# A change to a kernel

A Trainium2 kernel in raw Bass for eight cores. Each change is traced through the code before it is run; then its result is given, and at the end why.

## The inputs

The reference program's inputs, by name, type and shape, before any split over the cores:

~~~text
L0_attn_x: float32 [8, 2048, 1024]
L0_attn_Wq: float32 [1024, 1024]
L0_attn_Wk: float32 [1024, 1024]
L0_attn_Wv: float32 [1024, 1024]
L0_attn_Wo: float32 [1024, 1024]
L0_ffn_cn_w1: float32 [1024, 1024]
L0_ffn_cn_b1: float32 [1024]
L0_ffn_cn_w2: float32 [1024, 512]
L0_ffn_cn_b2: float32 [512]
L0_ffn_cn_w3: float32 [512, 256]
L0_ffn_cn_b3: float32 [256]
L0_ffn_cn_w4: float32 [256, 1]
L0_ffn_cn_b4: float32 [1]
L0_ffn_gc_w1: float32 [1024, 512]
L0_ffn_gc_b1: float32 [512]
L0_ffn_gc_w2: float32 [512, 256]
L0_ffn_gc_b2: float32 [256]
L0_ffn_gc_w3: float32 [256, 1]
L0_ffn_gc_b3: float32 [1]
L0_ffn_adaptive_range: float32 [1]
~~~

## The kernel

This version passes the check below. Parts that the changes do not touch are left out, as marked.

~~~python
import numpy as np
import concourse.bass as bass
import concourse.mybir as mybir
from concourse.bass_utils import run_bass_kernel_spmd
from contextlib import ExitStack
F32 = mybir.dt.float32
F16 = mybir.dt.float16
AF = mybir.ActivationFunctionType
ALU = mybir.AluOpType
AX = mybir.AxisListType
S = 2048
D = 1024
NCH = 8
NTT = 16
NKT = 16
QT = 512
NQT = 4
FT = 256
NF = S // FT
NCY = 3 * NF
NG = NCH * NQT
BATCHES = [3, 3, 3, 3, 2, 2]
LN_EPS = 1e-5
ATT_EPS = 1e-6
FILL = [[(0, 2), (2, 3), (3, 9)], [(9, 11), (11, 12), (12, 18)], [(18, 21), (21, 24), (24, 24)]]
KV = [1, 5, 10]
def build_nc():
    nc = bass.Bass("TRN2", target_bir_lowering=False)
    x_h = nc.dram_tensor("x", [S, D], F32, kind="ExternalInput")
    wqT = nc.dram_tensor("wqT", [D, D], F32, kind="ExternalInput")
    wkT = nc.dram_tensor("wkT", [D, D], F32, kind="ExternalInput")
    wvT = nc.dram_tensor("wvT", [D, D], F32, kind="ExternalInput")
    woT = nc.dram_tensor("woT", [D, D], F32, kind="ExternalInput")
    w1_h = nc.dram_tensor("w1", [D, D], F32, kind="ExternalInput")
    w2_h = nc.dram_tensor("w2", [D, 512], F32, kind="ExternalInput")
    w3_h = nc.dram_tensor("w3", [512, 256], F32, kind="ExternalInput")
    gw1_h = nc.dram_tensor("gw1", [D, 512], F32, kind="ExternalInput")
    gw2_h = nc.dram_tensor("gw2", [512, 256], F32, kind="ExternalInput")
    ident_s = nc.dram_tensor("ident", [128, 128], F32, kind="ExternalInput")
    bias_s = nc.dram_tensor("bias", [128, 20], F32, kind="ExternalInput")
    sc3_s = nc.dram_tensor("sc3", [1, 3], F32, kind="ExternalInput")
    w4gc_s = nc.dram_tensor("w4gc", [128, 4], F32, kind="ExternalInput")
    out_h = nc.dram_tensor("out", [S, D], F32, kind="ExternalOutput")
    qk_d = nc.dram_tensor("qk_d", [2 * NCH, 128, 2 * S], F16, kind="Internal")
    v_d = nc.dram_tensor("v_d", [S, D], F32, kind="Internal")
    with ExitStack() as ctx:
        def sbt(name, shape, dt=F32):
            return ctx.enter_context(nc.sbuf_tensor(name, shape, dt))
        def sem(name):
            return ctx.enter_context(nc.semaphore(name))
        A = sbt("slotA", [128, 16384])
        B = sbt("slotB", [128, 16384])
        C = sbt("slotC", [128, 16384])
# ... lines 54 to 56 left out
        wblk = [sbt("wblk0", [128, 1024]), sbt("wblk1", [128, 1024])]
        co = sbt("co", [128, 6 * FT])
        ident = sbt("identb", [128, 128])
        bias = sbt("biasb", [128, 20])
        sc3 = sbt("sc3b", [128, 3])
        w4gc = sbt("w4gcb", [128, 4])
        onesk = sbt("onesk", [128, 64])
        small = sbt("small", [128, 240])
        ps = [ctx.enter_context(nc.psum_tensor(f"sc{i}", [128, 1024], F32)) for i in range(3)]
        acc_b = ctx.enter_context(nc.psum_tensor("accp", [128, 512], F32))
        den_b = ctx.enter_context(nc.psum_tensor("denp", [128, 512], F32))
        bank = [ps[i // 2][:, (i % 2) * 512:(i % 2) * 512 + 512] for i in range(6)]
        bank += [acc_b[:, :], den_b[:, :]]
        th, ka, kb, km, al, be = (co[:, i * FT:(i + 1) * FT] for i in range(6))
        x_in = [sem(f"x_in{r}") for r in range(8)]
        const_in = sem("const_in")
# ... lines 73 to 75 left out
        gw_in = sem("gw_in")
        gw2_in = sem("gw2_in")
        wv_in = [sem(f"wv_in{i}") for i in range(4)]
        blk_in = [sem("blk_in0"), sem("blk_in1")]
        wo_in = [sem("wo_in0"), sem("wo_in1")]
        qkv_in = [sem("qkv_in0"), sem("qkv_in1")]
        v_st = [sem(f"v_st{r}") for r in range(4)]
        qk_st = [sem("qk_st0"), sem("qk_st1")]
        xre_in = [sem("xre_in0"), sem("xre_in1")]
        out_st = [sem("out_st0"), sem("out_st1")]
        ms_done = sem("ms_done")
        bn_done = sem("bn_done")
        ag_done = sem("ag_done")
        lnv = sem("lnv")
        std_done = sem("std_done")
        xnt_done = sem("xnt_done")
        axn_done = sem("axn_done")
        xtp_done = sem("xtp_done")
        xhi_done = sem("xhi_done")
        xlo_done = sem("xlo_done")
        gmm_done = sem("gmm_done")
        gact_done = sem("gact_done")
        gcoef_done = sem("gcoef_done")
        mtmp_done = sem("mtmp_done")
        mspl_done = sem("mspl_done")
        w2s_done = sem("w2s_done")
        rep_done = sem("rep_done")
        s1t_done = sem("s1t_done")
        s1_done = sem("s1_done")
        a_done = sem("a_done")
        p1c_done = sem("p1c_done")
        uv_done = sem("uv_done")
        mixt_done = sem("mixt_done")
        mix_done = sem("mix_done")
        ge_done = sem("ge_done")
        sp_done = sem("sp_done")
        c2_done = sem("c2_done")
        c3_done = sem("c3_done")
        c4_done = sem("c4_done")
        th_done = sem("th_done")
        kv_done = sem("kv_done")
        abt_done = sem("abt_done")
        ab_done = sem("ab_done")
        fin_done = sem("fin_done")
        wvh_done = sem("wvh_done")
        wvl_done = sem("wvl_done")
        vprj_done = sem("vprj_done")
        va_done = sem("va_done")
        wbh_done = sem("wbh_done")
        wbl_done = sem("wbl_done")
        prj_done = sem("prj_done")
        qkhi_done = sem("qkhi_done")
        qklo_done = sem("qklo_done")
        wos_done = sem("wos_done")
        sc_done = sem("sc_done")
        sig_done = sem("sig_done")
        av_done = sem("av_done")
        asum_done = sem("asum_done")
        raw_done = sem("raw_done")
        den_done = sem("den_done")
        rcp_done = sem("rcp_done")
        nrm_done = sem("nrm_done")
        ahi_done = sem("ahi_done")
        alo_done = sem("alo_done")
        wo_done = sem("wo_done")
        res_done = sem("res_done")
        tw_done = sem("tw_done")
        oadd_done = sem("oadd_done")
        block = ctx.enter_context(nc.Block())
        xn_hi = A16[:, 0:16384]
        xn_lo = A16[:, 16384:32768]
# ... lines 147 to 165 left out
        v_uv = [B[:, r * 4096 + 2048: r * 4096 + 4096] for r in range(2)]
        g1_hl = [B16[:, 16384:18432], B16[:, 18432:20480]]
        g2_hl = [B16[:, 20480:21504], B16[:, 21504:22528]]
        s1_hl = [B16[:, 22528:23552], B16[:, 23552:24576]]
        g3_hl = [B16[:, 24576:25088], B16[:, 25088:25600]]
        w3_hl = [B16[:, 25600:26624], B16[:, 26624:27648]]
        gring = [B[:, 13824 + r * 512: 14336 + r * 512] for r in range(3)]
        w4_hl = [B16[:, 30720:30976], B16[:, 30976:31232]]
        p1sb = [B[:, 15872:16128], B[:, 16128:16384]]
# ... lines 175 to 192 left out
        recip = co[:, 512:1024]
        cnb1, cnb2, cnb3 = bias[:, 0:8], bias[:, 8:12], bias[:, 12:14]
        gb1, gb2 = bias[:, 14:18], bias[:, 18:20]
        rstd, nmr = small[:, 0:16], small[:, 16:32]
        ab = small[:, 32:64]
# ... lines 198 to 206 left out
        def sums_upto(i):
            return (i // NKT) * 15 + max(i % NKT, 1)
        def x_tile(t):
            return bass.AP(x_h, t * 128 * 1024, [[1024, 128], [1, 1024]])
        def rows(src, kc, n):
            return bass.AP(src, kc * 128 * n, [[n, 128], [1, n]])
        def chunks(src, nk, n):
            return bass.AP(src, 0, [[n, 128], [128 * n, nk], [1, n]])
        def v_cols(i):
            return bass.AP(wvT, (i % 2) * 512 * D + (i // 2) * 512, [[D, 128], [128 * D, 4], [1, 512]])
        def qk_rows(n):
            return bass.AP(qk_d, n * 128 * 2 * S, [[2 * S, 128], [1, 2 * S]])
        def v_pair(pair):
            return bass.AP(v_d, pair * 128, [[D, 128], [128 * D, NKT], [1, 128]])
        def pair_cols(src, pair):
            return bass.AP(src, pair * 128, [[D, 128], [128 * D, 8], [1, 128]])
        def two(a):
            return a.unsqueeze(1).broadcast_to([128, 2, FT])
        def as2(a):
            return a.rearrange("p (c t) -> p c t", c=2)
        @block.sync
        def _(sp):
# ... lines 229 to 235 left out
            for t in range(4, 8):
                sp.dma_start(x_sb[t], x_tile(t)).then_inc(x_in[t], 16)
            sp.dma_start(bias[:, :], bias_s.ap()).then_inc(const_in, 16)
            sp.dma_start(sc3[:, :], bass.AP(sc3_s, 0, [[0, 128], [1, 3]])).then_inc(const_in, 16)
            sp.dma_start(w4gc[:, :], w4gc_s.ap()).then_inc(const_in, 16)
# ... lines 241 to 266 left out
            for n in range(2 * NCH):
# ... lines 268 to 279 left out
                sp.wait_ge(qklo_done, 4 * (n + 1))
                sp.dma_start(qk_rows(n), qkst[n % 2]).then_inc(qk_st[n % 2], 16)
            for r in range(4):
                sp.wait_ge(v_st[r], 16 * 8)
            for r in range(2):
                sp.wait_ge(qk_st[r], 16 * 8)
            sp.wait_ge(a_done, 24 * NF)
            for pair in range(NCH):
# ... lines 288 to 312 left out
        def _(pool):
            pool.wait_ge(xnt_done, 2)
            pool.tensor_tensor(axn, xnt[0], xnt[1], ALU.add).then_inc(axn_done, 1)
            for t in range(2, NTT):
                pool.wait_ge(xnt_done, t + 1)
                pool.wait_ge(axn_done, t - 1)
                pool.tensor_tensor(axn, axn, xnt[t % 2], ALU.add).then_inc(axn_done, 1)
        @block.tensor
        def _(pe):
            def transposes(t):
                pe.wait_ge(xnt_done, t + 1)
                if t >= 2:
                    pe.wait_ge(xlo_done, t - 1)
                for c in range(NCH):
                    tp = pe.transpose(ps[t % 2][:, c * 128:(c + 1) * 128],
                                      xnt[t % 2][:, c * 128:(c + 1) * 128], ident[:, :])
                tp.then_inc(xtp_done, 1)
            def values(h, t):
# ... lines 331 to 337 left out
                for kc in range(NCH):
                    if kc % 4 == 0 and t == 0:
                        pe.wait_ge(wvl_done, 2 * h + kc // 4 + 1)
                    ks = slice(kc * 512, (kc + 1) * 512)
# ... lines 342 to 346 left out
            def queries_keys(n):
                whi, wlo = w16[n % 3]
                pe.wait_ge(wbl_done, n + 1)
                for qt in range(NQT):
# ... lines 351 to 362 left out
                    mm.then_inc(prj_done, 1)
            def layer1(f, lo, hi):
                for u in range(lo, hi):
                    oc, m = u // 3, u % 3
                    b = bank[u % 4][:, 0:FT]
                    if f == 0 and u < 4:
                        pe.wait_ge(qklo_done, 8 * NCH - 4 + u + 1)
                    else:
                        v = 24 * f + u - 4
                        if v % 3 == 0:
                            pe.wait_ge(p1c_done, v // 3 + 1)
                        else:
                            pe.wait_ge(uv_done, 2 * (v // 3) + v % 3)
                    if u == 0:
                        pe.wait_ge(s1_done, 2 * (f + 1))
                    if f == 0:
                        pe.wait_ge(mspl_done, 24)
                    for kc in range(4):
                        if m == 0:
                            rh = s1_hl[0][:, kc * FT:(kc + 1) * FT]
                            rl = s1_hl[1][:, kc * FT:(kc + 1) * FT]
                        else:
                            c = kc + 4 if m == 1 else kc
                            rh = xhv[:, c, f * FT:(f + 1) * FT]
                            rl = xlv[:, c, f * FT:(f + 1) * FT]
                        wh = m_hi[m][kc][:, oc * 128:(oc + 1) * 128]
                        wl = m_lo[m][kc][:, oc * 128:(oc + 1) * 128]
                        pe.matmul(b, wh, rh, start=(kc == 0), stop=False)
                        pe.matmul(b, wh, rl, start=False, stop=False)
                        mm = pe.matmul(b, wl, rh, start=False, stop=(kc == 3))
                    mm.then_inc(a_done, 1)
# ... lines 394 to 414 left out
                for kc in range(8):
                    mm = pe.matmul(bank[7][:, oc:oc + 1],
                                   gw1_sb[:, kc * 512 + oc * 128: kc * 512 + (oc + 1) * 128],
                                   gcin[:, kc:kc + 1], start=(kc == 0), stop=(kc == 7))
            mm.then_inc(gmm_done, 1)
            queries_keys(2)
            pe.wait_ge(gact_done, 5)
            pe.wait_ge(gw2_in, 16)
            for oc in range(2):
                for kc in range(4):
                    mm = pe.matmul(bank[6][:, oc:oc + 1],
                                   gw2_sb[:, kc * 256 + oc * 128: kc * 256 + (oc + 1) * 128],
                                   gch1[:, kc:kc + 1], start=(kc == 0), stop=(kc == 3))
            mm.then_inc(gmm_done, 1)
            queries_keys(3)
            pe.wait_ge(gact_done, 7)
            pe.wait_ge(rep_done, 6)
            for kc in range(2):
                mm = pe.matmul(bank[7][:, 0:1], w3g_rep[:, kc * 128:(kc + 1) * 128],
                               gch2[:, kc:kc + 1], start=(kc == 0), stop=(kc == 1))
            mm.then_inc(gmm_done, 1)
            for n in range(4, 2 * NCH):
                queries_keys(n)
            layer1(0, 0, 24)
            for f in range(NF):
                for c in range(3):
                    cy = 3 * f + c
                    if cy == 0:
                        pe.wait_ge(gact_done, 8)
                        pe.wait_ge(w2s_done, 6)
                    else:
                        pe.wait_ge(th_done, cy)
                        if c == 1 and f > 0:
                            pe.wait_ge(ab_done, f)
                    for kc in range(8):
                        pe.wait_ge(sp_done, 14 * cy + 2 * (kc // 2) + 2)
                        rh = g1_hl[0][:, kc * FT:(kc + 1) * FT]
                        rl = g1_hl[1][:, kc * FT:(kc + 1) * FT]
                        for oc in range(4):
                            o = kc * 512 + oc * 128
                            b = bank[4 + oc][:, 0:FT]
                            pe.matmul(b, w2_hl[0][:, o:o + 128], rh, start=(kc == 0), stop=False)
                            pe.matmul(b, w2_hl[0][:, o:o + 128], rl, start=False, stop=False)
                            mm = pe.matmul(b, w2_hl[1][:, o:o + 128], rh, start=False, stop=(kc == 7))
                            if kc == 7:
                                mm.then_inc(c2_done, 1)
                    if f + 1 < NF:
                        layer1(f + 1, *FILL[c][0])
                    for kc in range(4):
                        pe.wait_ge(sp_done, 14 * cy + 8 + 2 * (kc // 2) + 2)
                        rh = g2_hl[0][:, kc * FT:(kc + 1) * FT]
                        rl = g2_hl[1][:, kc * FT:(kc + 1) * FT]
                        for oc in range(2):
                            o = kc * 256 + oc * 128
                            b = bank[4 + oc][:, 0:FT]
                            pe.matmul(b, w3_hl[0][:, o:o + 128], rh, start=(kc == 0), stop=False)
                            pe.matmul(b, w3_hl[0][:, o:o + 128], rl, start=False, stop=False)
                            mm = pe.matmul(b, w3_hl[1][:, o:o + 128], rh, start=False, stop=(kc == 3))
                            if kc == 3:
                                mm.then_inc(c3_done, 1)
                    if c == 0 and f > 0:
                        pe.wait_ge(kv_done, 10 * f)
                        for h in range(2):
                            hs = slice(h * 128, (h + 1) * 128)
                            pe.matmul(bank[7][:, 2 * h:2 * h + 1], km[0:1, hs], one[0:1, :],
                                      start=True, stop=True)
                            mm = pe.matmul(bank[7][:, 2 * h + 1:2 * h + 2], ka[0:1, hs], one[0:1, :],
                                           start=True, stop=True)
                        mm.then_inc(abt_done, 1)
                    if f + 1 < NF:
                        layer1(f + 1, *FILL[c][1])
                    pe.wait_ge(sp_done, 14 * (cy + 1))
                    for kc in range(2):
                        rh = g3_hl[0][:, kc * FT:(kc + 1) * FT]
                        rl = g3_hl[1][:, kc * FT:(kc + 1) * FT]
                        ws = slice(kc * 128, (kc + 1) * 128)
                        pe.matmul(bank[6][:, 0:FT], w4_hl[0][:, ws], rh, start=(kc == 0), stop=False)
                        pe.matmul(bank[6][:, 0:FT], w4_hl[0][:, ws], rl, start=False, stop=False)
                        mm = pe.matmul(bank[6][:, 0:FT], w4_hl[1][:, ws], rh, start=False, stop=(kc == 1))
                    mm.then_inc(c4_done, 1)
                    if f + 1 < NF:
                        layer1(f + 1, *FILL[c][2])
            def score_step(i):
                kt, qc, pair = i % NKT, (i // NKT) % NQT, i // 64
                q, k = q_hl[pair % 2], k_hl[pair % 2]
                b = ps[i % 3]
                if i % 64 == 0:
                    pe.wait_ge(qkv_in[pair % 2], 48 * (pair // 2 + 1))
                if i >= 3:
                    pe.wait_ge(sig_done, i - 2)
                kh, kl = slice(kt * 128, (kt + 1) * 128), slice(S + kt * 128, S + (kt + 1) * 128)
                qh, ql = slice(qc * QT, (qc + 1) * QT), slice(S + qc * QT, S + (qc + 1) * QT)
                pe.matmul(b[:, 0:512], k[0:64, kh], q[0:64, qh], start=True, stop=False)
                pe.matmul(b[:, 512:1024], k[64:128, kh], q[64:128, qh], start=True, stop=False)
                pe.matmul(b[:, 0:512], k[0:64, kl], q[0:64, qh], start=False, stop=False)
                pe.matmul(b[:, 512:1024], k[64:128, kl], q[64:128, qh], start=False, stop=False)
                pe.matmul(b[:, 0:512], k[0:64, kh], q[0:64, ql], start=False, stop=True)
                pe.matmul(b[:, 512:1024], k[64:128, kh], q[64:128, ql],
                          start=False, stop=True).then_inc(sc_done, 1)
            def value_step(i):
                kt, n, pair = i % NKT, i // NKT, i // 64
                v, w = v_sb[pair % 2], sig[i % 6]
                pe.wait_ge(sig_done, i + 1)
                if kt == 0 and n > 0:
                    pe.wait_ge(raw_done, n)
                pe.matmul(acc_b[0:64, :], v[:, kt * 128: kt * 128 + 64], w[:, 0:512],
                          start=(kt == 0), stop=(kt == NKT - 1))
                pe.matmul(acc_b[64:128, :], v[:, kt * 128 + 64: kt * 128 + 128], w[:, 512:1024],
                          start=(kt == 0), stop=(kt == NKT - 1)).then_inc(av_done, 1)
            def denominators(n):
                pe.wait_ge(asum_done, 15 * (n + 1))
                if n > 0:
                    pe.wait_ge(rcp_done, n)
                else:
                    pe.wait_ge(ab_done, NF)
                pe.matmul(den_b[0:64, :], onesk[:, :], asum[n % 2][:, 0:512], start=True, stop=True)
                pe.matmul(den_b[64:128, :], onesk[:, :], asum[n % 2][:, 512:1024],
                          start=True, stop=True).then_inc(den_done, 1)
            pe.wait_ge(th_done, NCY)
            behind = range(0)
            for n in range(NG):
                i = n * NKT
                for b, size in enumerate(BATCHES):
                    for r in range(size):
                        score_step(i + r)
                    if n == 0 and b == 0:
                        pe.wait_ge(kv_done, 10 * NF)
                        for h in range(2):
# ... lines 543 to 548 left out
                    for step in behind:
                        value_step(step)
                    if n > 0 and b == 1:
                        denominators(n - 1)
                    behind = range(i, i + size)
# ... lines 554 to 576 left out
        def _(dve):
# ... lines 578 to 580 left out
            def stats(t):
                g, r = t // 4, t % 4
                dve.wait_ge(x_in[t % 8], 16 * (t // 8 + 1))
                for h in range(2):
                    dve.bn_stats(bnst[:, r * 12 + h * 6: r * 12 + h * 6 + 6],
                                 x_sb[t % 8][:, h * 512:(h + 1) * 512]).then_inc(bn_done, 1)
                dve.wait_ge(bn_done, 2 * (t + 1))
                if g > 0 and r == 0:
                    dve.wait_ge(lnv, 7 * g)
                dve.bn_aggr(mv[:, 2 * r:2 * r + 2], bnst[:, r * 12:(r + 1) * 12]).then_inc(ag_done, 1)
# ... lines 591 to 607 left out
            def low_half(t):
                ts_ = slice(t * 128, (t + 1) * 128)
                dve.wait_ge(xhi_done, t + 1)
                dve.tensor_tensor(xlv[:, :, ts_], ps[t % 2].ap().rearrange("p (c t) -> p c t", c=NCH),
                                  xhv[:, :, ts_], ALU.subtract).then_inc(xlo_done, 1)
            def value_weights(i):
                h, ks = i // 2, slice((i % 2) * 2048, (i % 2 + 1) * 2048)
                dve.wait_ge(wvh_done, i + 1)
                dve.tensor_tensor(wv_lo[h][:, ks], wv_st[h][:, ks], wv_hi[h][:, ks],
                                  ALU.subtract).then_inc(wvl_done, 1)
# ... lines 618 to 638 left out
            def low_weights(n):
                dve.wait_ge(wbh_done, n + 1)
                dve.tensor_tensor(w16[n % 3][1], wblk[n % 2][:, :], w16[n % 3][0],
                                  ALU.subtract).then_inc(wbl_done, 1)
            def low_results(g):
                n, o = g // 4, (g % 4) * QT
                st = qkst[n % 2]
                dve.wait_ge(qkhi_done, g + 1)
                dve.tensor_tensor(st[:, S + o: S + o + QT], bank[g % 4], st[:, o:o + QT],
                                  ALU.subtract).then_inc(qklo_done, 1)
            def combine(j):
# ... lines 650 to 652 left out
                if j == 0:
                    dve.wait_ge(vprj_done, 2 * NTT)
                    dve.wait_ge(w2s_done, 2)
                    dve.wait_ge(gmm_done, 1)
                else:
                    dve.wait_ge(mspl_done, 6 * j)
                dve.tensor_copy(m_hi[0][j], wa).then_inc(mspl_done, 1)
                dve.tensor_tensor(mtmp, wc, wa, ALU.subtract if first else ALU.add).then_inc(mtmp_done, 1)
                dve.wait_ge(mspl_done, 6 * j + 1)
                dve.tensor_tensor(m_lo[0][j], wa, m_hi[0][j], ALU.subtract).then_inc(mspl_done, 1)
                dve.wait_ge(mspl_done, 6 * j + 2)
                dve.wait_ge(mtmp_done, 2 * j + 1)
                if first:
                    dve.scalar_tensor_tensor(wa, wa, -1.0, wc, ALU.mult,
                                             ALU.subtract).then_inc(mtmp_done, 1)
                else:
                    dve.tensor_tensor(wa, wc, wa, ALU.subtract).then_inc(mtmp_done, 1)
                for m, src in ((1, mtmp), (2, wa)):
                    if m == 2:
                        dve.wait_ge(mtmp_done, 2 * j + 2)
                    dve.tensor_copy(m_hi[m][j], src).then_inc(mspl_done, 1)
                    dve.wait_ge(mspl_done, 6 * j + 2 * m + 1)
                    dve.tensor_tensor(m_lo[m][j], src, m_hi[m][j], ALU.subtract).then_inc(mspl_done, 1)
            def net_tables():
                dve.wait_ge(const_in, 64)
                dve.wait_ge(gmm_done, 2)
                for kc in range(2):
                    dve.tensor_copy(w3g_rep[:, kc * 128:(kc + 1) * 128],
                                    w4gc[:, 2 + kc:3 + kc].broadcast_to([128, 128])).then_inc(rep_done, 1)
                dve.tensor_scalar(b4h, sc3[:, 0:1], 0.5, None, ALU.mult).then_inc(rep_done, 1)
                dve.tensor_scalar(gb3h, sc3[:, 1:2], 0.5, None, ALU.mult).then_inc(rep_done, 1)
                dve.tensor_scalar(coef_a, sc3[:, 2:3], 0.3, None, ALU.mult).then_inc(rep_done, 1)
                dve.tensor_scalar(coef_t, sc3[:, 2:3], 0.7, None, ALU.mult).then_inc(rep_done, 1)
            def late_weights():
                dve.wait_ge(w3_in, 16)
                dve.wait_ge(prj_done, 8 * NCH)
                dve.wait_ge(qk_st[0], 16 * NCH)
                dve.tensor_copy(w3_hl[0], w3_st).then_inc(w2s_done, 1)
                dve.wait_ge(w2s_done, 3)
# ... lines 692 to 698 left out
            def sums(f):
                fs = slice(f * FT, (f + 1) * FT)
                if f == 0:
                    dve.wait_ge(xlo_done, NTT)
                    dve.wait_ge(wbl_done, 2 * NCH)
                    dve.wait_ge(prj_done, 8 * NCH - 4)
                else:
                    dve.wait_ge(s1_done, 2 * f)
                    if f > 1:
                        dve.wait_ge(mixt_done, 12 * (f - 1))
                for h in range(2):
                    src = xhv if h == 0 else xlv
                    t4 = wblk[h].ap().rearrange("p (c t) -> p c t", c=4)
                    dve.tensor_tensor(t4[:, 0:2, :], src[:, 0:2, fs], src[:, 4:6, fs],
                                      ALU.add).then_inc(s1t_done, 1)
                    dve.tensor_tensor(t4[:, 2:4, :], src[:, 2:4, fs], src[:, 6:8, fs],
                                      ALU.subtract).then_inc(s1t_done, 1)
                dve.wait_ge(s1t_done, 5 * f + 4)
                dve.tensor_tensor(wblk[0][:, :], wblk[0][:, :], wblk[1][:, :],
                                  ALU.add).then_inc(s1t_done, 1)
                dve.wait_ge(s1t_done, 5 * f + 5)
                if f > 0:
                    dve.wait_ge(a_done, 24 * (f - 1) + 22)
                dve.tensor_copy(s1_hl[0], wblk[0][:, :]).then_inc(s1_done, 1)
                dve.wait_ge(s1_done, 2 * f + 1)
                dve.tensor_tensor(s1_hl[1], wblk[0][:, :], s1_hl[0],
                                  ALU.subtract).then_inc(s1_done, 1)
            def adds(f, lo, hi):
                for u in range(lo, hi):
                    oc, m = u // 3, u % 3
                    if m == 0:
                        continue
                    k = 8 * f + oc
                    dve.wait_ge(p1c_done, k + 1)
                    dve.wait_ge(a_done, 24 * f + u + 1)
                    dst = (u_sb if m == 1 else v_uv)[f % 2][:, oc * FT:(oc + 1) * FT]
                    if u == 1 and f == 0:
                        dve.wait_ge(mspl_done, 24)
                    if u == 1 and f == 1:
                        dve.wait_ge(gmm_done, 4)
                        dve.wait_ge(w2s_done, 4)
                    dve.tensor_tensor(dst, bank[u % 4][:, 0:FT], p1sb[k % 2],
                                      ALU.add).then_inc(uv_done, 1)
            def split(pc, dst, o):
                cy, k = pc // 7, pc % 7
                dve.wait_ge(ge_done, 14 * cy + 2 * (k + 1))
                if cy > 0:
                    if k < 4:
                        dve.wait_ge(c2_done, 4 * cy)
                    elif k < 6:
                        dve.wait_ge(c3_done, 2 * cy)
                    else:
                        dve.wait_ge(c4_done, cy)
                dve.tensor_copy(dst[0][:, o:o + 512], gring[pc % 3]).then_inc(sp_done, 1)
                dve.wait_ge(sp_done, 2 * pc + 1)
                dve.tensor_tensor(dst[1][:, o:o + 512], gring[pc % 3], dst[0][:, o:o + 512],
                                  ALU.subtract).then_inc(sp_done, 1)
            def mix(f, c, q):
                pc = 7 * (3 * f + c) + q
                u = as2(u_sb[f % 2][:, q * 512:(q + 1) * 512])
                v = as2(v_uv[f % 2][:, q * 512:(q + 1) * 512])
                dst = as2(gring[pc % 3])
                n = 12 * f + (q if c == 1 else 4 + 2 * q)
                dve.wait_ge(sp_done, 2 * (pc - 2) if q > 2 else 2 * (pc - q))
                if q == 0:
                    dve.wait_ge(kv_done, 10 * f + KV[c - 1])
                    dve.wait_ge(uv_done, 16 * (f + 1))
                if c == 1:
                    dve.tensor_tensor(dst, v, two(ka), ALU.mult).then_inc(mixt_done, 1)
                    dve.wait_ge(mixt_done, n + 1)
                    dve.tensor_tensor(dst, dst, u, ALU.add).then_inc(mix_done, 1)
                else:
                    tmp = as2(wblk[0][:, 0:512])
                    if q > 0:
                        dve.wait_ge(mix_done, 8 * f + 4 + q)
                    else:
                        dve.wait_ge(s1_done, 2 * min(f + 2, NF))
                    dve.tensor_tensor(dst, v, two(be), ALU.mult).then_inc(mixt_done, 1)
                    dve.tensor_tensor(tmp, u, two(al), ALU.mult).then_inc(mixt_done, 1)
                    dve.wait_ge(mixt_done, n + 2)
                    dve.tensor_tensor(dst, dst, tmp, ALU.add).then_inc(mix_done, 1)
            def couple(f, c):
                k = 10 * f + ([0] + KV)[c]
                dve.wait_ge(th_done, 3 * f + c + 1)
                if f == 0 and c == 0:
                    dve.wait_ge(gcoef_done, 2)
                if c == 0:
                    if f > 0:
                        dve.wait_ge(abt_done, f)
                    dve.tensor_scalar(ka, th, coef_a, coef_b, ALU.mult,
                                      ALU.add).then_inc(kv_done, 1)
                elif c == 1:
                    dve.tensor_scalar(kb, th, coef_a, coef_b, ALU.mult,
                                      ALU.add).then_inc(kv_done, 1)
                    dve.wait_ge(kv_done, k + 1)
                    dve.tensor_tensor(km, ka, kb, ALU.mult).then_inc(kv_done, 1)
                    dve.tensor_tensor(be, ka, kb, ALU.add).then_inc(kv_done, 1)
                    dve.wait_ge(kv_done, k + 2)
                    dve.tensor_scalar(al, km, -1.0, 1.0, ALU.mult,
                                      ALU.add).then_inc(kv_done, 1)
                else:
                    dve.tensor_scalar(kb, th, coef_a, coef_b, ALU.mult,
                                      ALU.add).then_inc(kv_done, 1)
# ... lines 802 to 811 left out
            for n in range(2 * NCH):
                for qt in range(NQT):
                    if n == 2 * NCH - 1 and qt == 1:
                        sums(0)
                    low_results(4 * n + qt)
                    if qt == 0 and n + 2 < 2 * NCH:
                        low_weights(n + 2)
                if n in (1, 2, 3, 4):
# ... lines 820 to 828 left out
            dve.tensor_scalar(coef_b, coef_b, 0.1, None, ALU.add).then_inc(gcoef_done, 1)
            dve.wait_ge(qk_st[1], 16 * NCH)
            for q in range(4):
                split(q, g1_hl, q * 512)
            sums(1)
            for f in range(NF):
                for c in range(3):
                    pc = 7 * (3 * f + c)
                    more = f + 1 < NF
                    split(pc + 4, g2_hl, 0)
                    split(pc + 5, g2_hl, 512)
                    if more:
                        adds(f + 1, *FILL[c][0])
                    split(pc + 6, g3_hl, 0)
                    if more:
                        adds(f + 1, *FILL[c][1])
                    if c < 2:
                        lo, hi = FILL[c][2]
                        couple(f, c)
                        mix(f, c + 1, 0)
                        mix(f, c + 1, 1)
                        if more:
                            adds(f + 1, lo, (lo + hi) // 2)
                        split(pc + 7, g1_hl, 0)
                        mix(f, c + 1, 2)
                        split(pc + 8, g1_hl, 512)
                        if more:
                            adds(f + 1, (lo + hi) // 2, hi)
                        mix(f, c + 1, 3)
                        split(pc + 9, g1_hl, 1024)
                        split(pc + 10, g1_hl, 1536)
                    else:
                        if more:
                            for q in range(4):
                                split(pc + 7 + q, g1_hl, q * 512)
                        couple(f, c)
                        if f + 2 < NF:
                            sums(f + 2)
            def scale_tables():
                dve.wait_ge(ab_done, NF)
                dve.tensor_tensor(s_x, abv[:, :, 0], rstd, ALU.mult).then_inc(fin_done, 1)
                dve.tensor_tensor(s_t, abv[:, :, 1], rstd, ALU.mult).then_inc(fin_done, 1)
                dve.tensor_tensor(b_p, abv[:, :, 0], abv[:, :, 1], ALU.add).then_inc(fin_done, 1)
                dve.tensor_tensor(b_m, abv[:, :, 0], abv[:, :, 1], ALU.subtract).then_inc(fin_done, 1)
                dve.wait_ge(fin_done, 4)
                dve.tensor_scalar(s_x, s_x, 1.0, None, ALU.add).then_inc(fin_done, 1)
                dve.tensor_scalar(s_tn, s_t, -1.0, None, ALU.mult).then_inc(fin_done, 1)
                dve.tensor_tensor(b_p, b_p, nmr, ALU.mult).then_inc(fin_done, 1)
                dve.tensor_tensor(b_m, b_m, nmr, ALU.mult).then_inc(fin_done, 1)
            def split_wo(kc):
                ks = slice(kc * 1024, (kc + 1) * 1024)
                dve.wait_ge(wo_in[kc % 2], 16 * (kc // 2 + 1))
                dve.tensor_copy(wo_hi[:, ks], xre[kc % 2]).then_inc(wos_done, 1)
                dve.wait_ge(wos_done, 2 * kc + 1)
                dve.tensor_tensor(wo_lo[:, ks], xre[kc % 2], wo_hi[:, ks],
                                  ALU.subtract).then_inc(wos_done, 1)
            def normalise(n):
                dve.wait_ge(den_done, n + 1)
                dve.reciprocal(recip, den_b[:, :]).then_inc(rcp_done, 1)
                dve.wait_ge(rcp_done, n + 1)
                dve.wait_ge(raw_done, n + 1)
                dve.tensor_tensor(recip, raw, recip, ALU.mult).then_inc(nrm_done, 1)
                o = (n // NQT) * S + (n % NQT) * QT
                dve.wait_ge(nrm_done, n + 1)
                dve.tensor_copy(at_hi[:, o:o + QT], recip).then_inc(ahi_done, 1)
                dve.wait_ge(ahi_done, n + 1)
                dve.tensor_tensor(at_lo[:, o:o + QT], recip, at_hi[:, o:o + QT],
                                  ALU.subtract).then_inc(alo_done, 1)
            for n in range(NG):
                acc = asum[n % 2]
                for kt in range(1, NKT):
                    i = n * NKT + kt
                    dve.wait_ge(sig_done, i + 1)
                    if kt == 1:
                        if n > 1:
                            dve.wait_ge(den_done, n - 1)
                        dve.scalar_tensor_tensor(acc, sig[(i - 1) % 6], ATT_EPS / 128.0, sig[i % 6],
                                                 ALU.add, ALU.add).then_inc(asum_done, 1)
                    else:
                        dve.wait_ge(asum_done, n * 15 + kt - 1)
                        dve.tensor_tensor(acc, acc, sig[i % 6], ALU.add).then_inc(asum_done, 1)
                    if kt == 3 and n > 0:
                        normalise(n - 1)
                if n == 0:
# ... lines 913 to 916 left out
            for t in range(NTT):
                r = t % 2
                dve.wait_ge(res_done, 2 * (t + 1))
                for k, (dst, src, s) in enumerate(((0, 2, s_t), (3, 1, s_t), (1, 3, s_tn), (2, 0, s_tn))):
                    dve.scalar_tensor_tensor(rest[r][:, dst * 256:(dst + 1) * 256],
                                             xre[r][:, src * 256:(src + 1) * 256], s[:, t:t + 1],
                                             rest[r][:, dst * 256:(dst + 1) * 256],
                                             ALU.mult, ALU.add).then_inc(tw_done, 1)
                dve.wait_ge(tw_done, 4 * (t + 1))
# ... lines 926 to 930 left out
        def _(act):
            def normal(t):
                act.wait_ge(x_in[t % 8], 16 * (t // 8 + 1))
                act.wait_ge(lnv, 7 * (t // 4 + 1))
                if t >= 2:
                    act.wait_ge(xtp_done, t - 1)
                    act.wait_ge(axn_done, max(t - 2, 1))
                act.activation(xnt[t % 2], x_sb[t % 8], AF.Identity, bias=nmr[:, t:t + 1],
                               scale=rstd[:, t:t + 1]).then_inc(xnt_done, 1)
            def high_half(t):
                ts_ = slice(t * 128, (t + 1) * 128)
                act.wait_ge(xtp_done, t + 1)
                act.copy(xhv[:, :, ts_],
                         ps[t % 2].ap().rearrange("p (c t) -> p c t", c=NCH)).then_inc(xhi_done, 1)
            def deviations(g):
                act.wait_ge(lnv, 7 * g + 1)
                act.activation(std, ve, AF.Sqrt).then_inc(std_done, 1)
            def value_weights(i):
                h, ks = i // 2, slice((i % 2) * 2048, (i % 2 + 1) * 2048)
                act.wait_ge(wv_in[i], 16)
                act.copy(wv_hi[h][:, ks], wv_st[h][:, ks]).then_inc(wvh_done, 1)
            def values_out(i):
                act.wait_ge(vprj_done, i + 1)
                if i >= 4:
                    act.wait_ge(v_st[i % 4], 16 * (i // 4))
                act.copy(vst[i % 4], bank[4 + i % 4]).then_inc(va_done, 1)
            def high_weights(n):
                act.wait_ge(blk_in[n % 2], 16 * (n // 2 + 1))
                if n >= 3:
                    act.wait_ge(prj_done, 4 * (n - 2))
                act.copy(w16[n % 3][0], wblk[n % 2][:, :]).then_inc(wbh_done, 1)
            def high_results(g):
                n, o = g // 4, (g % 4) * QT
                act.wait_ge(prj_done, g + 1)
                if g % 4 == 0:
                    if n >= 2:
                        act.wait_ge(qk_st[n % 2], 16 * (n // 2))
                    elif n == 0:
                        for r in range(4):
                            act.wait_ge(v_st[r], 16 * 8)
                act.copy(qkst[n % 2][:, o:o + QT], bank[g % 4]).then_inc(qkhi_done, 1)
# ... lines 972 to 976 left out
            value_weights(1)
            for t in range(NTT):
                if t + 2 < NTT:
                    if t % 4 == 2:
                        deviations((t + 2) // 4)
                    normal(t + 2)
                if t + 1 < NTT:
                    high_half(t + 1)
                if t in (10, 11):
                    value_weights(t - 8)
                values_out(t)
            high_weights(0)
            for t in range(NTT):
                values_out(NTT + t)
                if t == 0:
                    high_weights(1)
            def p1_copies(f, lo, hi):
                for u in range(lo, hi):
                    if u % 3 == 0:
                        k = 8 * f + u // 3
                        act.wait_ge(a_done, 24 * f + u + 1)
                        if k >= 2:
                            act.wait_ge(uv_done, 2 * (k - 1))
                        act.copy(p1sb[k % 2], bank[u % 4][:, 0:FT]).then_inc(p1c_done, 1)
            def gelu_pair(cy, k):
                pc = 7 * cy + k
                f, c = cy // 3, cy % 3
                for e in range(2):
                    dst = gring[pc % 3][:, e * FT:(e + 1) * FT]
                    if k < 4:
                        oc = 2 * k + e
                        if c == 0:
                            act.wait_ge(uv_done, 2 * (8 * f + oc) + 1)
                            src = u_sb[f % 2][:, oc * FT:(oc + 1) * FT]
                            if pc >= 3:
                                act.wait_ge(sp_done, 2 * (pc - 2))
                        else:
                            act.wait_ge(mix_done, 8 * f + 4 * (c - 1) + k + 1)
                            src = dst
                        b = cnb1[:, oc:oc + 1]
                    elif k < 6:
                        oc = 2 * (k - 4) + e
                        act.wait_ge(c2_done, 4 * cy + oc + 1)
                        act.wait_ge(sp_done, 2 * (pc - 2))
                        src, b = bank[4 + oc][:, 0:FT], cnb2[:, oc:oc + 1]
                    else:
                        act.wait_ge(c3_done, 2 * cy + e + 1)
                        act.wait_ge(sp_done, 2 * (pc - 2))
                        src, b = bank[4 + e][:, 0:FT], cnb3[:, e:e + 1]
                    act.activation(dst, src, AF.Gelu, bias=b).then_inc(ge_done, 1)
            def ab_copy(f):
                act.wait_ge(abt_done, f + 1)
                act.copy(ab[:, 4 * f:4 * f + 4], bank[7][:, 0:4]).then_inc(ab_done, 1)
            act.wait_ge(const_in, 64)
            for n in range(2 * NCH):
                for qt in range(NQT):
                    high_results(4 * n + qt)
                    if qt == 0 and n + 2 < 2 * NCH:
                        high_weights(n + 2)
                if n == 0:
                    act.wait_ge(gmm_done, 1)
                    act.copy(gcin, bank[6][:, 0:8]).then_inc(gact_done, 1)
                elif n == 1:
                    act.wait_ge(gmm_done, 2)
                    for oc in range(4):
                        act.activation(gch1[:, oc:oc + 1], bank[7][:, oc:oc + 1], AF.Gelu,
                                       bias=gb1[:, oc:oc + 1]).then_inc(gact_done, 1)
                elif n == 2:
                    act.wait_ge(gmm_done, 3)
                    for oc in range(2):
                        act.activation(gch2[:, oc:oc + 1], bank[6][:, oc:oc + 1], AF.Gelu,
                                       bias=gb2[:, oc:oc + 1]).then_inc(gact_done, 1)
                elif n == 3:
                    act.wait_ge(gmm_done, 4)
                    act.wait_ge(rep_done, 6)
                    act.activation(thg, bank[7][:, 0:1], AF.Tanh, bias=gb3h,
                                   scale=0.5).then_inc(gact_done, 1)
            act.wait_ge(qk_st[0], 16 * NCH)
            p1_copies(0, 0, 24)
            for k in range(4):
                gelu_pair(0, k)
            for f in range(NF):
                for c in range(3):
                    cy = 3 * f + c
                    more = f + 1 < NF
                    gelu_pair(cy, 4)
                    gelu_pair(cy, 5)
                    if more:
                        p1_copies(f + 1, *FILL[c][0])
                    gelu_pair(cy, 6)
                    if c == 0 and f > 0:
                        ab_copy(f - 1)
                    if more:
                        p1_copies(f + 1, *FILL[c][1])
                    if c == 2 and more:
                        for k in range(4):
                            gelu_pair(cy + 1, k)
                    act.wait_ge(c4_done, cy + 1)
                    if cy > 0:
                        act.wait_ge(kv_done, 10 * ((cy - 1) // 3) + KV[(cy - 1) % 3])
                    act.activation(th, bank[6][:, 0:FT], AF.Tanh, bias=b4h,
                                   scale=0.5).then_inc(th_done, 1)
                    if c < 2:
                        lo, hi = FILL[c][2]
                        if more:
                            p1_copies(f + 1, lo, (lo + hi) // 2)
                        gelu_pair(cy + 1, 0)
                        gelu_pair(cy + 1, 1)
                        if more:
                            p1_copies(f + 1, (lo + hi) // 2, hi)
                        gelu_pair(cy + 1, 2)
                        gelu_pair(cy + 1, 3)
            for i in range(NG * NKT):
                act.wait_ge(sc_done, i + 1)
                if i >= 6:
# ... lines 1092 to 1094 left out
                if i == BATCHES[0] - 1:
                    ab_copy(NF - 1)
                elif i % NKT == BATCHES[0] - 1:
                    n = i // NKT - 1
                    act.wait_ge(av_done, NKT * (n + 1))
# ... lines 1100 to 1106 left out
            for t in range(NTT):
# ... lines 1108 to 1113 left out
                act.activation(rv[:, 0:4:3, :], xv[:, 0:4:3, :], AF.Identity,
                               bias=b_p[:, t:t + 1], scale=s_x[:, t:t + 1]).then_inc(res_done, 1)
                act.activation(rv[:, 1:3, :], xv[:, 1:3, :], AF.Identity,
                               bias=b_m[:, t:t + 1], scale=s_x[:, t:t + 1]).then_inc(res_done, 1)
    return nc
_NC_CACHE = {}
def _get_nc():
    if "nc" not in _NC_CACHE:
        _NC_CACHE["nc"] = build_nc()
    return _NC_CACHE["nc"]
def _prep_shared(inputs):
    f32 = np.float32
    def g(k):
        return np.asarray(inputs[k], dtype=f32)
    def cols(k, n):
        return np.ascontiguousarray(g(k).reshape(n, 128).T)
    return {
# ... lines 1131 to 1139 left out
        "ident": np.eye(128, dtype=f32),
        "bias": np.concatenate([cols("L0_ffn_cn_b1", 8), cols("L0_ffn_cn_b2", 4),
                                cols("L0_ffn_cn_b3", 2), cols("L0_ffn_gc_b1", 4),
                                cols("L0_ffn_gc_b2", 2)], axis=1),
# ... lines 1144 to 1148 left out
def kernel(**inputs):
    x = np.asarray(inputs["L0_attn_x"], dtype=np.float32)
    shared = _prep_shared(inputs)
    in_maps = []
    for i in range(8):
        m = dict(shared)
        m["x"] = np.ascontiguousarray(x[i])
        in_maps.append(m)
    nc = _get_nc()
    res = run_bass_kernel_spmd(nc, in_maps, core_ids=list(range(8)))
    return np.stack([np.asarray(res.results[i]["out"]) for i in range(8)], axis=0)
~~~

## The check

Each version is built for the chip and then run in the instruction-level simulator with its race detector on. The run must end, and the outputs must be finite and agree with the reference within bounds. A version can fail by a data race, a semaphore race, a deadlock, NaN or inf, wrong values, a read of memory that it has not written, or a refusal by the build. The simulator fills memory that was never written with NaN and refuses most reads of bytes that still belong to an earlier tile.

## Change 1, to the kernel above

~~~diff
--- before.py
+++ after.py
@@ -108,6 +108,7 @@
         mixt_done = sem("mixt_done")
         mix_done = sem("mix_done")
         ge_done = sem("ge_done")
+        gh_done = sem("gh_done")
         sp_done = sem("sp_done")
         c2_done = sem("c2_done")
         c3_done = sem("c3_done")
@@ -447,7 +448,7 @@
                         if c == 1 and f > 0:
                             pe.wait_ge(ab_done, f)
                     for kc in range(8):
-                        pe.wait_ge(sp_done, 14 * cy + 2 * (kc // 2) + 2)
+                        pe.wait_ge(sp_done, 7 * cy + kc // 2 + 1)
                         rh = g1_hl[0][:, kc * FT:(kc + 1) * FT]
                         rl = g1_hl[1][:, kc * FT:(kc + 1) * FT]
                         for oc in range(4):
@@ -461,7 +462,7 @@
                     if f + 1 < NF:
                         layer1(f + 1, *FILL[c][0])
                     for kc in range(4):
-                        pe.wait_ge(sp_done, 14 * cy + 8 + 2 * (kc // 2) + 2)
+                        pe.wait_ge(sp_done, 7 * cy + 4 + kc // 2 + 1)
                         rh = g2_hl[0][:, kc * FT:(kc + 1) * FT]
                         rl = g2_hl[1][:, kc * FT:(kc + 1) * FT]
                         for oc in range(2):
@@ -483,7 +484,7 @@
                         mm.then_inc(abt_done, 1)
                     if f + 1 < NF:
                         layer1(f + 1, *FILL[c][1])
-                    pe.wait_ge(sp_done, 14 * (cy + 1))
+                    pe.wait_ge(sp_done, 7 * (cy + 1))
                     for kc in range(2):
                         rh = g3_hl[0][:, kc * FT:(kc + 1) * FT]
                         rl = g3_hl[1][:, kc * FT:(kc + 1) * FT]
@@ -742,15 +743,6 @@
             def split(pc, dst, o):
                 cy, k = pc // 7, pc % 7
                 dve.wait_ge(ge_done, 14 * cy + 2 * (k + 1))
-                if cy > 0:
-                    if k < 4:
-                        dve.wait_ge(c2_done, 4 * cy)
-                    elif k < 6:
-                        dve.wait_ge(c3_done, 2 * cy)
-                    else:
-                        dve.wait_ge(c4_done, cy)
-                dve.tensor_copy(dst[0][:, o:o + 512], gring[pc % 3]).then_inc(sp_done, 1)
-                dve.wait_ge(sp_done, 2 * pc + 1)
                 dve.tensor_tensor(dst[1][:, o:o + 512], gring[pc % 3], dst[0][:, o:o + 512],
                                   ALU.subtract).then_inc(sp_done, 1)
             def mix(f, c, q):
@@ -759,7 +751,7 @@
                 v = as2(v_uv[f % 2][:, q * 512:(q + 1) * 512])
                 dst = as2(gring[pc % 3])
                 n = 12 * f + (q if c == 1 else 4 + 2 * q)
-                dve.wait_ge(sp_done, 2 * (pc - 2) if q > 2 else 2 * (pc - q))
+                dve.wait_ge(sp_done, pc - 2 if q > 2 else pc - q)
                 if q == 0:
                     dve.wait_ge(kv_done, 10 * f + KV[c - 1])
                     dve.wait_ge(uv_done, 16 * (f + 1))
@@ -1009,7 +1001,7 @@
                             act.wait_ge(uv_done, 2 * (8 * f + oc) + 1)
                             src = u_sb[f % 2][:, oc * FT:(oc + 1) * FT]
                             if pc >= 3:
-                                act.wait_ge(sp_done, 2 * (pc - 2))
+                                act.wait_ge(sp_done, pc - 2)
                         else:
                             act.wait_ge(mix_done, 8 * f + 4 * (c - 1) + k + 1)
                             src = dst
@@ -1017,12 +1009,26 @@
                     elif k < 6:
                         oc = 2 * (k - 4) + e
                         act.wait_ge(c2_done, 4 * cy + oc + 1)
-                        act.wait_ge(sp_done, 2 * (pc - 2))
+                        act.wait_ge(sp_done, pc - 2)
                         src, b = bank[4 + oc][:, 0:FT], cnb2[:, oc:oc + 1]
                     else:
                         act.wait_ge(c3_done, 2 * cy + e + 1)
-                        act.wait_ge(sp_done, 2 * (pc - 2))
+                        act.wait_ge(sp_done, pc - 2)
                         src, b = bank[4 + e][:, 0:FT], cnb3[:, e:e + 1]
+                    if k < 4:
+                        hi, o = g1_hl[0], (2 * k + e) * FT
+                    elif k < 6:
+                        hi, o = g2_hl[0], (2 * (k - 4) + e) * FT
+                    else:
+                        hi, o = g3_hl[0], e * FT
+                    if cy > 0 and e == 0:
+                        if k < 4:
+                            act.wait_ge(c2_done, 4 * cy)
+                        elif k < 6:
+                            act.wait_ge(c3_done, 2 * cy)
+                        else:
+                            act.wait_ge(c4_done, cy)
+                    act.activation(hi[:, o:o + FT], src, AF.Gelu, bias=b).then_inc(gh_done, 1)
                     act.activation(dst, src, AF.Gelu, bias=b).then_inc(ge_done, 1)
             def ab_copy(f):
                 act.wait_ge(abt_done, f + 1)
~~~

### Trace

**Step 1. The diff, in order.**
- New semaphore `gh_done`.
- PE waits on `sp_done` for g1, g2 and g3 go from 14 counts a cycle to 7.
- `split` loses its `c2_done`/`c3_done`/`c4_done` waits, the `tensor_copy` into `dst[0]` and the wait on that copy. Only the subtract into `dst[1]` is left.
- `mix` waits on `sp_done` are halved.
- `gelu_pair` waits on `sp_done` are halved.
- `gelu_pair` gains, per `e`, a second Gelu of the same `src` into `g1_hl[0]`, `g2_hl[0]` or `g3_hl[0]` (fp16, FT columns), counted on `gh_done`. At `e == 0` with `cy > 0` it takes the waits that left `split`.

**Step 2. The new `sp_done` counts.** Piece `pc` now raises `sp_done` to `pc + 1`. In the first cycle PE at kc=0,1 waits for 1 and at kc=6,7 for 4. g2 at kc=0 waits for 5 and at kc=2 for 6; g3 waits for 7. At cy=11, g1 kc=0 waits for 78, the count after piece 77 (k=0). At cy=23, g3 waits for 168 = 7·24. For `mix(0,1,0)`, pc=7 and the wait is 7. With q=2, pc=9, the wait is again 7; with q=3, pc=10, it is 8, the release of piece 7 from slot 10%3=1. `gelu_pair` with pc=3 waits for 1, the release of piece 0 from slot 0. Every printed user of `sp_done` was rescaled.

**Step 3. Column ranges and dtypes.** The subtract reads `dst[0][:, o:o+512]`. For k=0, e=0,1 write 0:256 and 256:512; for k=3, 1536:1792 and 1792:2048. For k=4 and k=5 the ranges are 0:512 and 512:1024 of g2, and for k=6 they are 0:512 of g3. These equal `split`'s `o` of q·512, 0/512 and 0. A ScalarE fp16 write to SBUF from SBUF or PSUM fp32 is an ordinary operand pair, and it is not a PSUM write.

**Step 4. Does the in-place case destroy its source?** For c>0, k<4, `src = dst`. The new activation reads `src` and writes `hi` first; the second activation then overwrites `dst`. The high half is therefore a Gelu of the mixed value, not of a Gelu. `hi` is that same fp32 result rounded to fp16, so hi + lo still restores it.

**Step 5. Is `hi` finished when DVE reads it?** `gh_done` is waited on nowhere; `split` waits `ge_done, 14 * cy + 2 * (k + 1)`. The `gh` activation stands just before its `ge` activation on the same queue. The Trainium skill's PSUM page states that ScalarE's queue is strict FIFO and that an engine-attached update fires on completion; it does not spell out completion order across two activations. The code counts on such order within an engine: `couple` waits `kv_done, k + 2` for `km` while `be`, issued next, raises the same counter. This leaves a small doubt and no established fault.

**Step 6. The waits removed from `split`.** Does DVE overwrite `g1_hl[1]` while PE still reads it? ACT waits `c2_done, 4 * cy` at e=0 ahead of both Gelus, and DVE then waits for the `ge_done` of that piece, so PE's reads precede the subtract. The same holds for c3 with g2 and c4 with g3.

Can these ACT waits block? `gelu_pair(cy+1, 0)` asks for 4(cy+1), which `gelu_pair(cy, 5)` has already awaited. `gelu_pair(cy, 4)` asks for 2·cy of c3, and `gelu_pair(cy-1, 6)` awaited that. `gelu_pair(cy, 6)` asks for cy of c4, and the tanh of cy-1 awaited that. No cycle appears.

**Step 7. The first cycle, cy = 0.** The moved waits are skipped there, so the first write of `g1_hl[0]` needs another guard against earlier users of B. In the old code that first write was DVE's `tensor_copy`, standing after

`dve.wait_ge(qk_st[1], 16 * NCH)`

which is the store of the odd `qkst` slot, n=15 last. The new first writer is ACT. Its last wait of that kind is `act.wait_ge(qk_st[0], 16 * NCH)`, covering n=14 and the even slot only.

Does ACT inherit the odd store some other way? `gelu_pair(0,0)` waits `uv_done` 1 and 3. Piece 2 needs at most `uv_done` 11. Those increments come from DVE's `adds` for f=0, and the printed order must place them before the `qk_st[1]` wait, or at least does not show them after it: nothing printed between that wait and the four splits calls `adds(0, ...)`. PE's `layer1(0)` waits `qklo_done` 61 to 64, `s1_done` and `mspl_done`; these show that the staging was written, not that its DMA has read it. The sync queue issues that DMA only after `qklo_done` 64. Only piece 3 waits `sp_done` 1, which follows DVE's wait. Pieces 0 to 2 write `g1_hl[0]` columns 0:1536 with no ordering after the store of n=15.

**Step 8. Does `qkst[1]` overlap `g1_hl[0]`?** The `qkst` views are in left-out lines, so the printed guards must decide. A slot spans 4096 fp16 columns.
- `w3_hl` (25600:27648) is written by DVE after `qk_st[0]`, and `gring` (27648:30720) and `p1sb` (31744:32768) by ACT after `qk_st[0]`, none with `qk_st[1]`. The odd slot cannot lie there in a version that passes.
- `s1_hl` (22528:24576) is written by `sums(0)` before `low_results` of g=61 to 63, so it is not there either.

DVE's `qk_st[1]` wait stands directly before the g1 splits, and `g1_hl` is B16 16384:20480, exactly 4096 columns. That is the natural place for the odd slot. `g2_hl` adds only 1024 columns after it, so a 4096-column slot inside 16384:22528 would also cover part of `g1_hl[0]` unless it started at 18432. The wait would otherwise guard little that DVE writes next.

**Step 9. Consequence.** The DMA of n=15 reads `qkst[1]` from SBUF while ACT may write fp16 Gelu values into the same bytes. The Trainium skill's DMA page says that a DMA's completion is known only by the full semaphore count, and ACT never awaits that count before pieces 0 to 2. Timing may leave slack, since ACT runs 8 `p1_copies` first, but slack is no ordering, and a race detector judges ordering.

**Step 10. Remaining places.** PSUM banks 4 to 7 are now read twice by ACT. Reuse by PE is still behind `sp_done` and `th_done`, which follow the `ge` Gelus. `gh_done` adds one semaphore and no space.

**Step 11. Weighing.** Counts, ranges and later-cycle waits close. The lost guard in cycle 0 is unordered on every schedule, provided the odd staging slot lies under `g1_hl`, as the guards indicate. The weaker doubt of step 5 would be the same kind of fault. The forecast is a data race between the last q/k store and ACT's first high-half writes.

Verdict before the run: it fails with a data race (chance of passing: 15 in 100).

### Result

The version failed with a data race.

~~~text
RaceCondition: Single-core race (core 0)
WRITE(slotB) without proper synchronization with prior op READ(slotB) that updates qk_st1 to 128, but this WRITE only waited on qk_st1 >= 112. The prior op is SDMA packets on HWDGE queue of SP (qSPDynamicHW) engines 0,1,2,3,4,5,6,7,8,9,10,11,12,13,14,15 (#99 on engine 0).
Prior Instruction I-220 :  SP DMACopy out=[dt.float16@qk_d_set+7864320:[[4096, 128], [1, 4096]]] in=[dt.float16@slotB_set+16384:[[32768, 128], [1, 4096]]] queue=qSPDynamicHW mode=Copy oob_is_err=True cce_op=AluOpType.bypass single_packet=False ant_dge_precooked=True  update:S[qk_st1]+=16
Current Instruction I-19182 : ACT Activation out=[dt.float16@slotB_set+16384:[[32768, 128], [1, 256]]] in=[dt.float32@slotB_set:[[16384, 128], [1, 256]], dt.float32@biasb_set:[[20, 128], [1, 1]], 1, 0] func=ActivationFunctionType.Gelu  update:S[gh_done]++1
~~~

## Trying a fix

Step 7 found it: ACT's `gh_done` Gelu (I-19182) writes slotB+16384 holding only `qk_st1` >= 112, while the n=15 store (I-220) brings 128. ACT must await 128 before piece 0. Step 5's gap is the same slip: `split` awaits no `gh_done`.

~~~diff
--- before.py
+++ after.py
@@ -744,4 +744,5 @@
                 cy, k = pc // 7, pc % 7
                 dve.wait_ge(ge_done, 14 * cy + 2 * (k + 1))
+                dve.wait_ge(gh_done, 14 * cy + 2 * (k + 1))
                 dve.tensor_tensor(dst[1][:, o:o + 512], gring[pc % 3], dst[0][:, o:o + 512],
                                   ALU.subtract).then_inc(sp_done, 1)
@@ -1060,4 +1061,5 @@
             act.wait_ge(qk_st[0], 16 * NCH)
             p1_copies(0, 0, 24)
+            act.wait_ge(qk_st[1], 16 * NCH)
             for k in range(4):
                 gelu_pair(0, k)
~~~

The odd slot receives eight stores, so 16 * NCH is 128 and covers n=15; that store depends on `qklo_done` 64 and on no Gelu, so ACT cannot block it. `gh_done` rises twice a piece, just before `ge_done`, so the same count is reachable. First writes of `g2_hl` and `g3_hl` follow `sp_done` 3 and later, behind DVE's own guard. What remains is a hidden hazard in left-out views, which looks unlikely. Chance of passing: 88 in 100.

The patched version passed the check.

The run confirms the forecast for the version with both waits; it was not run on a chip. ACT's `qk_st[1]` wait cures the reported race. `dve.wait_ge(gh_done, ...)` likely adds more order than needed. "Step 5's gap is the same slip" is not shown: the message names only the store and ACT's write, and step 5 found "no established fault". The two-Gelu change is kept whole. "On no Gelu" holds only for the Gelus of `gelu_pair`: the `gch1` and `gch2` Gelus come before `qklo_done` 64, but they also stand before the new wait in ACT's order, so it still cannot block the store. The try's count of 3 is not the one that the first write of `g2_hl` meets: `gelu_pair(0, 4)` itself waits `sp_done` 2, and its `c2_done` wait brings 4 through PE, which is behind DVE's guard all the same.

## Why change 1 failed

The rule comes from the code and the message: a compute engine may rewrite a buffer that a DMA reads only once it is ordered after that DMA's completion, here its full semaphore count. The Trainium skill's DMA page agrees that only the full count shows completion.

Before the change, DVE's `tensor_copy` made the first write, behind its own `dve.wait_ge(qk_st[1], 16 * NCH)`. On a chip nothing else orders ACT's write after the store, so late timing would store Gelu values into `qk_d`; not run.

The trace in hindsight. The forecast was right, by the real cause. Step 7 decided it, and its account of the inherited waits holds.

Step 8 has one false count: "`g2_hl` adds only 1024 columns after it". It spans 20480:22528, which is 2048; the step's own range and its start of 18432 need 2048.

Step 8 placed `qkst[1]` by elimination, because its view is in left-out lines. The message confirms 16384:20480, so the proviso in step 11 falls away.

Step 5's doubt is not settled by the patched version's run: it adds the `gh_done` wait together with the `qk_st[1]` wait, so it does not show whether the first is needed.

To carry over. When a first write to a reused buffer moves to another engine, check that the new writer is ordered after the full count of every earlier DMA reading those bytes, by its own wait or through another engine's semaphore, especially in a first cycle where the moved waits are skipped.
